# A change to a kernel

A Trainium2 kernel in raw Bass. Each change is traced through the code before it is run; then its result is given, and at the end why.

## The inputs

From the reference program:

~~~python
kernel_name = 'mk_adj_resnorm_d1_adj_512_ba9077'
_drawn_inputs = setup_inputs
def setup_inputs(seed: int = 0):
    np.random.seed(seed)
    _w = jnp.asarray
    def _rec_inputs():
        import jax
        import jax.numpy as jnp
        _gk = jax.random.key(seed)
        x = 7.22e-05 + 1 * jax.random.normal(jax.random.fold_in(_gk, 1), (128, 64, 512), jnp.float32)
        _a = jax.random.bernoulli(jax.random.fold_in(_gk, 2), 0.125, (64, 64))
        _a = jnp.logical_or(_a, jnp.swapaxes(_a, -1, -2))
        _a = jnp.logical_or(_a, jnp.eye(64, dtype=bool))
        adj = _a.astype(jnp.int32)
        return x, adj
    x, adj = _rec_inputs()
    def _L0_gnn_setup():
        import jax, jax.numpy as jnp
        import numpy as np
        LEAKY_ALPHA = 0.01
        NEG_INF = -1000000000.0
        LN_EPS = 1e-05
        def _gat_heads(x, adj, W, a):
            O = W.shape[-1]
            Wh = jnp.einsum('bnf,hfo->bhno', x, W)
            f1 = jnp.einsum('bhno,ho->bhn', Wh, a[:, :O])
            f2 = jnp.einsum('bhno,ho->bhn', Wh, a[:, O:])
            e = f1[:, :, :, None] + f2[:, :, None, :]
            e = jnp.where(e > 0, e, LEAKY_ALPHA * e)
            e = jnp.where(adj[None, None] > 0, e, NEG_INF)
            attn = jax.nn.softmax(e, axis=-1)
            return jnp.einsum('bhnm,bhmo->bhno', attn, Wh)
        key = jax.random.key(seed)
        ks = jax.random.split(key, 10)
        B, N, F_in, F_hid, H, F_out, D_ff = (8, 2048, 512, 512, 4, 512, 512)
        s = 0.05
        return {'enc_inputs': jax.random.normal(ks[0], (B, N, F_in), jnp.float32), 'adj': jax.random.randint(ks[1], (N, N), 0, 2, jnp.int32), 'W_heads': jax.random.normal(ks[2], (H, F_in, F_hid), jnp.float32) * s, 'a_heads': jax.random.normal(ks[3], (H, 2 * F_hid), jnp.float32) * s, 'W_out': jax.random.normal(ks[4], (H * F_hid, F_out), jnp.float32) * s, 'a_out': jax.random.normal(ks[5], (2 * F_out,), jnp.float32) * s, 'w1': jax.random.normal(ks[6], (F_out, D_ff), jnp.float32) * s, 'b1': jnp.zeros((D_ff,), jnp.float32), 'w2': jax.random.normal(ks[7], (D_ff, F_out), jnp.float32) * s, 'b2': jnp.zeros((F_out,), jnp.float32), 'ln_gamma': jnp.ones((F_out,), jnp.float32), 'ln_beta': jnp.zeros((F_out,), jnp.float32)}
    _L0_gnn_all = _L0_gnn_setup()
    _L0_gnn_in = {k: v for k, v in _L0_gnn_all.items() if k in ('W_heads', 'a_heads', 'W_out', 'a_out', 'w1', 'b1', 'w2', 'b2', 'ln_gamma', 'ln_beta', )}
    del _L0_gnn_all
    return {
        "x": x,
        "adj": adj,
        "L0_gnn_W_heads": _L0_gnn_in["W_heads"],
        "L0_gnn_a_heads": _L0_gnn_in["a_heads"],
        "L0_gnn_W_out": _L0_gnn_in["W_out"],
        "L0_gnn_a_out": _L0_gnn_in["a_out"],
        "L0_gnn_w1": _L0_gnn_in["w1"],
        "L0_gnn_b1": _L0_gnn_in["b1"],
        "L0_gnn_w2": _L0_gnn_in["w2"],
        "L0_gnn_b2": _L0_gnn_in["b2"],
        "L0_gnn_ln_gamma": _L0_gnn_in["ln_gamma"],
        "L0_gnn_ln_beta": _L0_gnn_in["ln_beta"],
    }
def setup_inputs(seed=0):
    import zlib
    import numpy as np
    out = dict(_drawn_inputs(seed))
    spreads = {'L0_gnn_b1': (0.0, 0.1),
     'L0_gnn_b2': (0.0, 0.1),
     'L0_gnn_ln_gamma': (1.0, 0.2),
     'L0_gnn_ln_beta': (0.0, 0.1)}
    factors = {}
    for name, (base, spread) in spreads.items():
        noise = np.random.default_rng([zlib.crc32(name.encode()), seed]).standard_normal(out[name].shape)
        drawn = base * np.exp(spread * noise) if base else spread * noise
        out[name] = jnp.asarray(drawn.astype(out[name].dtype))
    for name, factor in factors.items():
        out[name] = (out[name] * factor).astype(out[name].dtype)
    return out
~~~

## The kernel

This version passes the check below. Parts that the changes do not touch are left out, as marked.

~~~python
from contextlib import ExitStack
import numpy as np
def build(nc, x, x_t, adj, w_heads, a_heads, w_out, a_out, w1, b1, w2, b2, gamma, beta, mid, out):
    layers_block(nc, x, x_t, adj, w_heads, a_heads, w_out, a_out, mid)
    ffn_block(nc, x, w1, b1, w2, b2, gamma, beta, mid, out)
def layers_block(nc, x, x_t, adj, w_heads, a_heads, w_out, a_out, mid):
    import concourse.bass as bass
    from concourse import mybir
    F32, F32R = mybir.dt.float32, mybir.dt.float32r
    ALU, ACT = mybir.AluOpType, mybir.ActivationFunctionType
    AX = mybir.AxisListType.X
    P = 128
    N = adj.shape[0]
    NH, F, O = w_heads.shape
    FT = F // P
    OT = O // P
    CB = 4
    CP = CB // 2
    T = CB * N
    CHUNKS = x.shape[0] // T
    TILES = NH * OT
    GQ = FT * CP
    LAG = 3
# ... lines 24 to 27 left out
    with ExitStack() as ctx:
        def sb(name, shape, dt=F32):
            return ctx.enter_context(nc.sbuf_tensor(name, shape, dt))
        def sem(name):
            return ctx.enter_context(nc.semaphore(name))
        wh_hi = sb("wh_hi", [P, NH, FT, O], F32R)
        wh_lo = sb("wh_lo", [P, NH, FT, O], F32R)
        wo_hi = sb("wo_hi", [P, TILES, O], F32R)
        wo_lo = sb("wo_lo", [P, TILES, O], F32R)
        u = sb("u", [P, FT, 2 * NH])
        a_row = sb("a_row", [P, 2, O])
        x_dup = sb("x_dup", [P, F])
# ... lines 40 to 45 left out
        h_full = sb("h_full", [P, 2, T])
        h_hi = sb("h_hi", [P, RING, T], F32R)
        h_lo = sb("h_lo", [P, RING, T], F32R)
        logits = sb("logits", [P, CP, 2 * NH])
# ... lines 50 to 56 left out
        o_buf = sb("o_buf", [P, O])
# ... lines 58 to 67 left out
        limit = sb("limit", [P, N])
        def bank(name):
            return ctx.enter_context(nc.psum_tensor(name, [P, 512], F32))
# ... lines 71 to 80 stand in the diff
            sem("diag_done"), sem("spread_ps"), sem("scores_done"), sem("exps_done"))
        attn_done, attn_t_ps, attn_t_hi_done, attn_t_lo_done = (
            sem("attn_done"), sem("attn_t_ps"), sem("attn_t_hi_done"), sem("attn_t_lo_done"))
        front_step = sem("front_step")
        g_ps, g_hi_done, g_lo_done = sem("g_ps"), sem("g_hi_done"), sem("g_lo_done")
        h_ps_done, h_exp, h_min, h_elu, h_hi_done, h_lo_done, t_done = (
            sem("h_ps_done"), sem("h_exp"), sem("h_min"), sem("h_elu"), sem("h_hi_done"), sem("h_lo_done"),
            sem("t_done"))
        logits2_done, diag2_done, spread2_ps, scores2_done, exps2_done, attn2_done = (
            sem("logits2_done"), sem("diag2_done"), sem("spread2_ps"), sem("scores2_done"), sem("exps2_done"),
            sem("attn2_done"))
        attn2_t_ps, attn2_t_hi_done, attn2_t_lo_done = (
            sem("attn2_t_ps"), sem("attn2_t_hi_done"), sem("attn2_t_lo_done"))
        t_hi_done, t_lo_done, o_ps, o_exp, o_min, o_elu = (
            sem("t_hi_done"), sem("t_lo_done"), sem("o_ps"), sem("o_exp"), sem("o_min"), sem("o_elu"))
        tail_step = sem("tail_step")
        block = ctx.enter_context(nc.Block())
# ... lines 98 to 108 stand in the diff
                eng.wait_ge(what, count)
        def chunks(eng, iteration):
            iteration(0, 0, first=True, last=False)
            iteration(1, 1, first=False, last=False)
            with eng.Fori(1, CHUNKS // 2 - 1, 1) as i:
                iteration(i * 2, 0, first=False, last=False)
                iteration(i * 2 + 1, 1, first=False, last=False)
            iteration(CHUNKS - 2, 0, first=False, last=False)
            iteration(CHUNKS - 1, 1, first=False, last=True)
        @block.sync
        def _(sp):
# ... lines 120 to 139 stand in the diff
                    sp.dma_start(x_dup[half * N:(half + 1) * N, :],
                                 x[bass.ts(c * CB + b, N), :]).then_inc(x_in, 16)
            def load_x_t(c, p):
                if p == 0:
                    after(sp, attn_t_ps, c * CP)
                sp.dma_start(attn_flat[:, p * F:(p + 1) * F], x_t[bass.ts(c * CP + p, P), :])\
                    .then_inc(x_t_in, 16)
# ... lines 147 to 151 left out
            def tail(c):
                for p in range(CP):
                    sp.wait_ge(o_elu, c * CP + p + 1)
                    sp.dma_start(mid[bass.ts(c * CP + p, P), :], o_buf[:, :]).then_inc(mid_out, 16)
# ... lines 156 to 162 stand in the diff
            tail(CHUNKS - 1)
            sp.wait_ge(mid_out, 16 * CP * CHUNKS)
# ... lines 165 to 183 stand in the diff
                    pe.wait_ge(attn_done, c + 1)
                else:
                    pe.wait_ge(attn_t_lo_done, c * CP + p)
                for h in range(NH):
                    twice = attn[:, p, h, :, :].rearrange("p d n -> p (d n)")
                    last = transpose(x_ps[0][:, h * P:(h + 1) * P], twice, ident[:, :])
                last.then_inc(attn_t_ps, 1)
            def gather(c, q):
                ft, p = q // CP, q % CP
# ... lines 193 to 204 stand in the diff
                last.then_inc(g_ps, 1)
            def head(c, v):
# ... lines 207 to 223 stand in the diff
                    hh, hl = (s[:, v % RING, p * P:(p + 1) * P] for s in (h_hi, h_lo))
                    to = t_ps[par][p][:, :]
                    mm(to, hh, wo_hi[:, v, :], start=v == 0, stop=False)
                    mm(to, hh, wo_lo[:, v, :], start=False, stop=False)
                    last = mm(to, hl, wo_hi[:, v, :], start=False, stop=v == TILES - 1)
                last.then_inc(t_done, 1)
            def spread2(c, in_loop):
                pe.wait_ge(diag2_done, c + 1)
                if in_loop:
                    pe.wait_ge(g_lo_done, (c + 2) * GQ)
# ... lines 234 to 242 left out
            def attend2(c, p):
# ... lines 244 to 248 left out
                to = x_ps[1][:, :]
                mm(to, attn2_t_hi[:, p, :], t_hi[:, :], start=True, stop=False)
                mm(to, attn2_t_hi[:, p, :], t_lo[:, :], start=False, stop=False)
# ... lines 252 to 292 stand in the diff
            spread2(CHUNKS - 1, False)
            transpose_attn2(CHUNKS - 1)
            attend2(CHUNKS - 1, 0)
            attend2(CHUNKS - 1, 1)
        @block.scalar
        def _(act):
            copy, exp = ACT.Copy, ACT.Exp
            def g_round(c, q):
                ft, p = q // CP, q % CP
                if q == 0:
# ... lines 303 to 309 stand in the diff
                if b == 0:
                    after(act, g_ps, c * GQ)
                act.activation(x_split[:, b, :], x_dup[:, :], copy).then_inc(x_hi_done, 1)
# ... lines 313 to 328 left out
            def t_round(c, par, p):
# ... lines 330 to 332 left out
                act.activation(t_hi[:, :], t_ps[par][p][:, :], copy).then_inc(t_hi_done, 1)
            def out_exp(c, p):
# ... lines 335 to 337 left out
                act.activation(o_buf[:, :], x_ps[1][:, :], exp).then_inc(o_exp, 1)
            def iteration(c, par, first, last):
                for q in range(GQ):
                    g_round(c, q)
                for v in range(TILES):
# ... lines 343 to 374 stand in the diff
            attn_t_round(0, 0)
            attn_t_round(0, 1)
            chunks(act, iteration)
            c, par = CHUNKS - 1, (CHUNKS - 1) % 2
# ... lines 379 to 382 left out
            t_round(c, par, 1)
            out_exp(c, 1)
# ... lines 385 to 397 stand in the diff
                tt(attn[:, :, :, 0, :], spread_view, f1, ALU.add).then_inc(front_step, 1)
                dve.wait_ge(front_step, base + 1)
                stt(sc, sc, ALPHA, sc, ALU.mult, ALU.max).then_inc(front_step, 1)
                dve.wait_ge(front_step, base + 2)
                tt(sc, sc, limit[:, :].unsqueeze(1).to_broadcast([P, CP * NH, N]), ALU.min)\
                    .then_inc(front_step, 1)
                dve.wait_ge(front_step, base + 3)
                nc.vector.tensor_reduce(row_max[:, :], sc, AX, ALU.max).then_inc(front_step, 1)
                dve.wait_ge(front_step, base + 4)
                tt(sc, sc, row_max[:, :].unsqueeze(2).to_broadcast([P, CP * NH, N]), ALU.subtract)\
                    .then_inc(scores_done, 1)
            def normalise(c):
                base = c * 6 + 4
# ... lines 411 to 413 left out
                nc.vector.reciprocal(row_inv[:, :], row_sum[:, :]).then_inc(front_step, 1)
                dve.wait_ge(front_step, base + 2)
                inv = row_inv[:, :].unsqueeze(2).to_broadcast([P, CP * NH, N])
                tt(attn_copy, scores_g, inv, ALU.mult)
                tt(scores_g, scores_g, inv, ALU.mult).then_inc(attn_done, 1)
            def attn_t_rest(c, p):
                dve.wait_ge(attn_t_hi_done, c * CP + p + 1)
                hi, lo = (s[:, p, :, :].rearrange("p h n -> p (h n)") for s in (attn_t_hi, attn_t_lo))
                tt(lo, x_ps[0][:, :], hi.bitcast(F32), ALU.subtract).then_inc(attn_t_lo_done, 1)
            def g_rest(c, q):
                ft, p = q // CP, q % CP
# ... lines 425 to 431 stand in the diff
                dve.wait_ge(a_row_in, 16 * (NH + 1))
                after(dve, mid_out, c * CP * 16)
                after(dve, diag2_done, c)
                base = c * (2 * CP - 1 + 6)
                for k in range(2 * CP):
                    p, j = k // 2, k % 2
                    done, by = (logits2_done, 1) if k == 2 * CP - 1 else (tail_step, 1)
                    if k:
                        dve.wait_ge(tail_step, base + k)
# ... lines 441 to 443 left out
            def scores2(c):
                base = c * (2 * CP - 1 + 6) + 2 * CP - 1
# ... lines 446 to 459 left out
            def normalise2(c):
                base = c * (2 * CP - 1 + 6) + 2 * CP - 1 + 4
# ... lines 462 to 471 left out
            def attn2_t_rest(c):
                dve.wait_ge(attn2_t_hi_done, c + 1)
                hi, lo = (s[:, :, :].rearrange("p a n -> p (a n)") for s in (attn2_t_hi, attn2_t_lo))
# ... lines 475 to 479 left out
            def out_elu(c, p):
                dve.wait_ge(o_exp, c * CP + p + 1)
                ts(o_buf[:, :], o_buf[:, :], 1.0, -1.0, ALU.min, ALU.add).then_inc(o_min, 1)
                dve.wait_ge(o_min, c * CP + p + 1)
                tt(o_buf[:, :], x_ps[1][:, :], o_buf[:, :], ALU.max).then_inc(o_elu, 1)
            def iteration(c, par, first, last):
                for q in range(GQ):
                    g_rest(c, q)
                if not first:
                    logits2_of(c - 1, 1 - par)
                for v in range(TILES):
                    dve.wait_ge(h_exp, c * TILES + v + 1)
                    full = h_full[:, v % 2, :]
# ... lines 493 to 523 stand in the diff
            dve.wait_ge(limit_done, 1)
# ... lines 525 to 545 stand in the diff
            attn_t_rest(0, 1)
            chunks(dve, iteration)
            c, par = CHUNKS - 1, (CHUNKS - 1) % 2
# ... lines 549 to 557 left out
        def _(pool):
            tt = nc.gpsimd.tensor_tensor
            def x_rest(c, b):
                n = c * CB + b
                pool.wait_ge(x_hi_done, n + 1)
                rest = x_split[N:P, b, :]
# ... lines 564 to 571 stand in the diff
                last.then_inc(diag_done, 1)
            def diagonal2(c):
                pool.wait_ge(logits2_done, c + 1)
                after(pool, attn2_done, c)
                tt(attn2[:, :, :], logits2[:, 1, :].unsqueeze(2).to_broadcast([P, CP, N]),
                   node_ident[:, :].unsqueeze(1).to_broadcast([P, CP, N]), ALU.mult).then_inc(diag2_done, 1)
            def iteration(c, par, first, last):
                if not first:
                    diagonal2(c - 1)
                for v in range(TILES):
                    pool.wait_ge(h_hi_done, c * TILES + v + 1)
                    tt(h_lo[:, v % RING, :], h_full[:, v % 2, :], h_hi[:, v % RING, :].bitcast(F32),
                       ALU.subtract).then_inc(h_lo_done, 1)
                    if not last:
# ... lines 586 to 592 stand in the diff
            pool.wait_ge(const_step, 2)
            nc.gpsimd.memset(same_batch[0:N, 0:N], 1.0).then_inc(const_step, 1)
# ... lines 595 to 597 left out
            nc.gpsimd.affine_select(out=ident[:, :], in_=ident[:, :], compare_op=ALU.not_equal, fill=1.0,
                                    base=0, pattern=[[-1, P]], channel_multiplier=1)\
                .then_inc(const_step, 1)
# ... lines 601 to 606 stand in the diff
            chunks(pool, iteration)
            diagonal2(CHUNKS - 1)
def ffn_block(nc, x, w1, b1, w2, b2, gamma, beta, mid, out):
# ... lines 610 to 613 left out
    P = 128
    F, D = w1.shape
    FT, DT = F // P, D // P
    CP = 2
    T = CP * P
    CHUNKS = x.shape[0] // T
# ... lines 620 to 622 left out
    with ExitStack() as ctx:
        def sb(name, shape, dt=F32):
            return ctx.enter_context(nc.sbuf_tensor(name, shape, dt))
        def sem(name):
            return ctx.enter_context(nc.semaphore(name))
# ... lines 628 to 632 left out
        b2_row, gamma_row, beta_row = sb("b2_row", [P, F]), sb("gamma_row", [P, F]), sb("beta_row", [P, F])
# ... lines 634 to 636 left out
        ob = sb("ob", [P, CP, F])
        xb = sb("xb", [P, CP, F])
        ot_hi, ot_lo = sb("ot_hi", [P, FT, T], F32R), sb("ot_lo", [P, FT, T], F32R)
        hid = sb("hid", [P, 2, T])
        hid_hi, hid_lo = sb("hid_hi", [P, DT, T], F32R), sb("hid_lo", [P, DT, T], F32R)
# ... lines 642 to 650 stand in the diff
        ot_ps = [bank(f"ot_ps{k}") for k in range(2)]
        hid_ps = [bank(f"hid_ps{k}") for k in range(2)]
        y_ps = [bank(f"y_ps{k}") for k in range(2)]
        w_in, row_in, o_load, x_load, store = (
            sem("w_in"), sem("row_in"), [sem(f"o_load{k}") for k in range(2)],
            [sem(f"x_load{k}") for k in range(2)], [sem(f"store{p}") for p in range(CP)])
        w_hi, w_lo, eye0, eye = sem("w_hi"), sem("w_lo"), sem("eye0"), sem("eye")
        ot_ps_done, ot_hi_done, ot_lo_done = sem("ot_ps_done"), sem("ot_hi_done"), sem("ot_lo_done")
        hid_ps_done, hid_done, hid_hi_done, hid_lo_done = (
# ... lines 660 to 672 stand in the diff
            with eng.Fori(1, CHUNKS // 2 - 1, 1) as i:
                iteration(i * 2, 0, last=False)
                iteration(i * 2 + 1, 1, last=False)
            iteration(CHUNKS - 2, 0, last=False)
            iteration(CHUNKS - 1, 1, last=True)
        @block.sync
        def _(sp):
            sp.dma_start(w1_f[:, :, :], w1.rearrange("(a p) d -> p a d", p=P)).then_inc(w_in, 16)
            sp.dma_start(w2_f[:, :, :], w2.rearrange("(a p) f -> p a f", p=P)).then_inc(w_in, 16)
            sp.dma_start(b1_col[:, :], b1).then_inc(row_in, 16)
            for to, row in ((b2_row, b2), (gamma_row, gamma), (beta_row, beta)):
                sp.dma_start(to[:, :], row.partition_broadcast(P)).then_inc(row_in, 16)
            def load(c, par):
# ... lines 686 to 688 left out
                sp.dma_start(o_in[:, par, :, :], mid_v[:, bass.ds(c * CP, CP), :]).then_inc(o_load[par], 16)
                sp.dma_start(x_in[:, par, :, :], x_v[:, bass.ds(c * CP, CP), :]).then_inc(x_load[par], 16)
            def save(c):
                for p in range(CP):
                    sp.wait_ge(res_done, c * CP + p + 1)
                    sp.dma_start(out[bass.ts(c * CP + p, P), :], res[:, p, :]).then_inc(store[p], 16)
# ... lines 695 to 703 stand in the diff
        def _(pe):
            mm, transpose = nc.tensor.matmul, nc.tensor.transpose
# ... lines 706 to 713 left out
            def iteration(c, par, last, next_turn):
                for dt in range(DT):
# ... lines 716 to 718 left out
                    to = hid_ps[dt % 2][:, 0:T]
# ... lines 720 to 727 left out
                for p in range(CP):
                    after(pe, y_done, (c - 1) * CP + p + 1)
                    for dt in range(DT):
# ... lines 731 to 733 left out
                        to = y_ps[p][:, :]
# ... lines 735 to 749 left out
        def _(act):
            def ot_round(c):
                for p in range(CP):
                    act.wait_ge(ot_ps_done, c * CP + p + 1)
                    after(act, hid_ps_done, c * DT)
# ... lines 755 to 762 stand in the diff
                        .then_inc(hid_done, 1)
                    act.wait_ge(hid_done, c * DT + dt + 1)
                    if dt == 0:
                        after(act, y_ps_done, c * CP)
# ... lines 767 to 780 stand in the diff
            act.wait_ge(eye, 2)
# ... lines 782 to 787 stand in the diff
            def ot_rest(c):
                for p in range(CP):
                    dve.wait_ge(ot_hi_done, c * CP + p + 1)
# ... lines 791 to 832 stand in the diff
            dve.wait_ge(w_hi, 2)
            tt(w2_lo[:, :, :], w2_f[:, :, :], w2_hi[:, :, :].bitcast(F32), ALU.subtract).then_inc(w_lo, 1)
# ... lines 835 to 840 stand in the diff
            def sums(c, par, turn):
                for p in range(CP):
                    n = c * CP + p
                    pool.wait_ge(o_load[par], turn * 16)
                    after(pool, y_done, n - CP + 1)
                    tt(ob[:, p, :], o_in[:, par, p, :], b2_row[:, :], ALU.add).then_inc(ob_done, 1)
                    pool.wait_ge(x_load[par], turn * 16)
                    after(pool, z_done, n - CP + 1)
                    tt(xb[:, p, :], x_in[:, par, p, :], beta_row[:, :], ALU.add).then_inc(xb_done, 1)
# ... lines 850 to 858 left out
            nc.gpsimd.affine_select(out=ident[:, :], in_=ident[:, :], compare_op=ALU.not_equal, fill=1.0,
                                    base=0, pattern=[[-1, P]], channel_multiplier=1).then_inc(eye, 1)
# ... lines 861 to 892 left out
~~~

## The check

Each version is built for the chip and then run in the instruction-level simulator with its race detector on. The run must end, and the outputs must be finite and agree with the reference within bounds. A version can fail by a data race, a semaphore race, a deadlock, NaN or inf, wrong values, a read of memory that it has not written, or a refusal by the build. The simulator fills memory that was never written with NaN and refuses most reads of bytes that still belong to an earlier tile.

## Change 1, to the kernel above

~~~diff
--- before.py
+++ after.py
@@ -71,10 +71,13 @@
         t_ps = [[bank(f"t_ps{k}{p}") for p in range(CP)] for k in range(2)]
         h_ps = [bank(f"h_ps{k}") for k in range(2)]
         x_ps = [bank(f"x_ps{k}") for k in range(2)]
+        g_banks = h_ps + x_ps
         adj_in, a_row_in, stage_in = sem("adj_in"), sem("a_row_in"), [sem(f"stage_in{k}") for k in range(4)]
+        wo_in = [sem(f"wo_in{k}") for k in range(3)]
         x_in, x_t_in, mid_out = sem("x_in"), sem("x_t_in"), sem("mid_out")
         const_step, const_done, limit_done = sem("const_step"), sem("const_done"), sem("limit_done")
-        stage_hi, stage_lo, u_done = sem("stage_hi"), sem("stage_lo"), sem("u_done")
+        wh_hi_done, wh_lo_done, u_done = sem("wh_hi_done"), sem("wh_lo_done"), sem("u_done")
+        wo_hi_done, wo_lo_done = sem("wo_hi_done"), sem("wo_lo_done")
         x_hi_done, x_lo_done = sem("x_hi_done"), sem("x_lo_done")
         logits_ps, logits_sb = sem("logits_ps"), sem("logits_sb")
         diag_done, spread_ps, scores_done, exps_done = (
@@ -98,11 +101,11 @@
         attn_flat = attn[:, :, :, :, :].rearrange("p a h d n -> p (a h d n)")
         attn_g = attn[:, :, :, :, :].rearrange("p a h d n -> p (a h) d n")
         scores_g, attn_copy = attn_g[:, :, 0, :], attn_g[:, :, 1, :]
-        stage = [attn_flat[:, 0:F], o_buf[:, :], h_full[:, :, :].rearrange("p a t -> p (a t)"),
-                 attn_flat[:, F:2 * F]]
+        stage = [attn_flat[:, 0:F], attn_flat[:, F:2 * F], h_full[:, :, :].rearrange("p a t -> p (a t)"),
+                 x_dup[:, :]]
+        wo_stage = [o_buf[:, :], a_row[:, 0, :], a_row[:, 1, :]]
         tiles = [(w_heads[h, ft * P:(ft + 1) * P, :], wh_hi[:, h, ft, :], wh_lo[:, h, ft, :])
                  for h in range(NH) for ft in range(FT)]
-        tiles += [(w_out[k * P:(k + 1) * P, :], wo_hi[:, k, :], wo_lo[:, k, :]) for k in range(TILES)]
         HEAD_TILES = NH * FT
         def after(eng, what, count):
             if not isinstance(count, int) or count > 0:
@@ -120,20 +123,17 @@
             for half in range(2):
                 sp.dma_start(adj_i[half * N:(half + 1) * N, :], adj).then_inc(adj_in, 16)
             for i, (source, _, _) in enumerate(tiles):
-                if i < HEAD_TILES and i % FT == 0:
+                if i % FT == 0:
                     h = i // FT
                     after(sp, u_done, 2 * FT * h)
                     sp.dma_start(a_row[:, :, :].rearrange("p a o -> p (a o)"),
                                  a_heads[h:h + 1, :].partition_broadcast(P)).then_inc(a_row_in, 16)
                 if i >= 4:
-                    sp.wait_ge(stage_lo, i - 3)
-                    if i - 4 < HEAD_TILES:
-                        sp.wait_ge(u_done, 2 * (i - 3))
+                    sp.wait_ge(wh_lo_done, i - 3)
+                    sp.wait_ge(u_done, 2 * (i - 3))
                 sp.dma_start(stage[i % 4], source).then_inc(stage_in[i % 4], 16)
+            sp.wait_ge(wh_lo_done, HEAD_TILES)
             sp.wait_ge(u_done, 2 * HEAD_TILES)
-            sp.dma_start(a_row[:, :, :].rearrange("p a o -> p (a o)"),
-                         a_out[0:1, :].partition_broadcast(P)).then_inc(a_row_in, 16)
-            sp.wait_ge(stage_lo, len(tiles))
             def load_x(c, b):
                 after(sp, x_lo_done, c * CB + b)
                 for half in range(2):
@@ -156,7 +156,11 @@
             def iteration(c, par, first, last):
                 if not last:
                     front(c + 1)
-                if not first:
+                if first:
+                    sp.wait_ge(wo_lo_done, TILES)
+                    sp.dma_start(a_row[:, :, :].rearrange("p a o -> p (a o)"),
+                                 a_out[0:1, :].partition_broadcast(P)).then_inc(a_row_in, 16)
+                else:
                     tail(c - 1)
             front(0)
             chunks(sp, iteration)
@@ -165,19 +169,17 @@
         @block.tensor
         def _(pe):
             mm, transpose = nc.tensor.matmul, nc.tensor.transpose
-            def logits_of(c, p):
-                if p == 0:
-                    pe.wait_ge(x_t_in, (c + 1) * CP * 16)
-                    after(pe, g_lo_done, c * GQ - 1)
-                else:
-                    pe.wait_ge(logits_sb, c * CP + p)
-                for ft in range(FT):
-                    last = mm(x_ps[0][:, 0:2 * NH], attn_flat[:, p * F + ft * P:p * F + (ft + 1) * P], u[:, ft, :],
-                              start=ft == 0, stop=ft == FT - 1)
+            def logits_of(c):
+                pe.wait_ge(x_t_in, (c + 1) * CP * 16)
+                after(pe, g_lo_done, c * GQ - 1)
+                for p in range(CP):
+                    for ft in range(FT):
+                        last = mm(x_ps[0][:, p * 2 * NH:(p + 1) * 2 * NH],
+                                  attn_flat[:, p * F + ft * P:p * F + (ft + 1) * P], u[:, ft, :],
+                                  start=ft == 0, stop=ft == FT - 1)
                 last.then_inc(logits_ps, 1)
             def spread(c):
                 pe.wait_ge(diag_done, c + 1)
-                pe.wait_ge(logits_sb, c * CP + CP)
                 mm(x_ps[0][:, :], same_batch[:, :], scores_g, start=True, stop=True).then_inc(spread_ps, 1)
             def transpose_attn(c, p):
                 if p == 0:
@@ -193,12 +195,14 @@
                 if q == 0:
                     pe.wait_ge(attn_t_lo_done, c * CP + CP)
                     pe.wait_ge(x_lo_done, (c + 1) * CB)
-                elif q == 1:
+                if q < 2:
+                    after(pe, h_elu, c * TILES - 1 + q)
+                elif q == 3:
                     after(pe, o_elu, (c - 1) * CP)
-                else:
-                    pe.wait_ge(g_lo_done, c * GQ + q - 1)
+                elif q > 3:
+                    pe.wait_ge(g_lo_done, c * GQ + q - 3)
                 for b in range(2):
-                    to = x_ps[q % 2][:, b * T:(b + 1) * T]
+                    to = g_banks[q % 4][:, b * T:(b + 1) * T]
                     xb = x_split[:, 2 * p + b, ft * P:(ft + 1) * P]
                     mm(to, xb, attn_t_hi[:, p, :, b * N:(b + 1) * N], start=True, stop=False)
                     last = mm(to, xb, attn_t_lo[:, p, :, b * N:(b + 1) * N], start=False, stop=True)
@@ -207,17 +211,21 @@
                 h, ot = v // OT, v % OT
                 after(pe, h_elu, c * TILES + v - 1)
                 to = h_ps[v % 2][:, 0:T]
+                if v == 1:
+                    pe.wait_ge(g_lo_done, (c + 1) * GQ)
                 for ft in range(FT):
                     if v == 0:
-                        pe.wait_ge(g_lo_done, c * GQ + (ft + 1) * CP)
+                        pe.wait_ge(g_lo_done, c * GQ + max((ft + 1) * CP, 5))
                     w_hi = wh_hi[:, h, ft, ot * P:(ot + 1) * P]
                     w_lo = wh_lo[:, h, ft, ot * P:(ot + 1) * P]
                     mm(to, w_hi, g_hi[:, h, ft, :], start=ft == 0, stop=False)
                     mm(to, w_hi, g_lo[:, h, ft, :], start=False, stop=False)
                     last = mm(to, w_lo, g_hi[:, h, ft, :], start=False, stop=ft == FT - 1)
                 last.then_inc(h_ps_done, 1)
-            def add_out(c, par, v):
+            def add_out(c, par, v, first=False):
                 pe.wait_ge(h_lo_done, c * TILES + v + 1)
+                if first:
+                    pe.wait_ge(wo_lo_done, v + 1)
                 if v == 0:
                     after(pe, t_lo_done, (c - 1) * CP)
                 for p in range(CP):
@@ -252,41 +260,38 @@
                 mm(to, attn2_t_lo[:, p, :], t_hi[:, :], start=False, stop=True).then_inc(o_ps, 1)
             def iteration(c, par, first, last):
                 for q in range(GQ):
+                    if q in (0, 2, 5) and not first:
+                        add_out(c - 1, 1 - par, TILES - LAG + q // 2, isinstance(c, int) and c == 1)
                     gather(c, q)
-                    if q in (1, 3, 5) and not first:
-                        add_out(c - 1, 1 - par, TILES - LAG + q // 2)
                 for v in range(TILES):
                     head(c, v)
                     if v >= LAG:
-                        add_out(c, par, v - LAG)
+                        add_out(c, par, v - LAG, first)
                     if not first:
                         if v == 1:
                             spread2(c - 1, True)
-                        if v == 5:
+                        if v == 7:
                             transpose_attn2(c - 1)
-                        if v == 7:
+                        if v == 9:
                             attend2(c - 1, 0)
-                        if v == 9:
+                        if v == 12:
                             attend2(c - 1, 1)
                     if not last:
                         if v == 1:
-                            logits_of(c + 1, 0)
-                        if v == 3:
-                            logits_of(c + 1, 1)
-                        if v == 6:
+                            logits_of(c + 1)
+                        if v == 5:
                             spread(c + 1)
-                        if v == 11:
+                        if v == 12:
                             transpose_attn(c + 1, 0)
-                        if v == 13:
+                        if v == 14:
                             transpose_attn(c + 1, 1)
             pe.wait_ge(u_done, 2 * HEAD_TILES)
             pe.wait_ge(const_done, 1)
-            logits_of(0, 0)
-            logits_of(0, 1)
+            logits_of(0)
             spread(0)
             transpose_attn(0, 0)
             transpose_attn(0, 1)
-            pe.wait_ge(stage_lo, len(tiles))
+            pe.wait_ge(wh_lo_done, HEAD_TILES)
             chunks(pe, iteration)
             for v in range(TILES - LAG, TILES):
                 add_out(CHUNKS - 1, (CHUNKS - 1) % 2, v)
@@ -303,7 +308,7 @@
                     after(act, h_ps_done, c * TILES)
                 act.wait_ge(g_ps, c * GQ + q + 1)
                 to = g_hi[:, :, ft, p * P:(p + 1) * P].rearrange("p h (b n) -> p b h n", b=2)
-                act.activation(to, x_ps[q % 2][:, :].rearrange("p (b h n) -> p b h n", b=2, h=NH), copy)\
+                act.activation(to, g_banks[q % 4][:, :].rearrange("p (b h n) -> p b h n", b=2, h=NH), copy)\
                     .then_inc(g_hi_done, 1)
             def x_round(c, b):
                 act.wait_ge(x_in, (c * CB + b + 1) * 32)
@@ -343,32 +348,46 @@
                     act.wait_ge(h_ps_done, c * TILES + v + 1)
                     after(act, h_lo_done, c * TILES + v - 1)
                     act.activation(h_full[:, v % 2, :], h_ps[v % 2][:, 0:T], exp).then_inc(h_exp, 1)
-                    if not first:
-                        if v == 3:
+                    if first:
+                        wo_round(v)
+                        if v > 0 and v + 2 < TILES:
+                            act.wait_ge(wo_lo_done, v)
+                            load_wo(v + 2)
+                    else:
+                        if v == 4:
                             exps2(c - 1)
-                        if v == 6:
+                        if v == 8:
                             attn2_t_round(c - 1)
                             t_round(c - 1, 1 - par, 0)
-                        if v == 8:
+                        if v == 10:
                             out_exp(c - 1, 0)
                             t_round(c - 1, 1 - par, 1)
-                        if v == 10:
+                        if v == 13:
                             out_exp(c - 1, 1)
                     if not last:
                         if v in (1, 3, 5, 7):
                             x_round(c + 1, v // 2)
                         if v == 9:
                             exps(c + 1)
-                        if v == 12:
+                        if v == 13:
                             attn_t_round(c + 1, 0)
-                        if v == 14:
+                        if v == 15:
                             attn_t_round(c + 1, 1)
                     act.wait_ge(h_elu, c * TILES + v + 1)
                     after(act, t_done, c * TILES + v - LAG)
                     act.activation(h_hi[:, v % RING, :], h_full[:, v % 2, :], copy).then_inc(h_hi_done, 1)
+            def load_wo(k):
+                act.dma_start(wo_stage[k % 3], w_out[k * P:(k + 1) * P, :]).then_inc(wo_in[k % 3], 16)
+            def wo_round(k):
+                act.wait_ge(wo_in[k % 3], 16 * (k // 3 + 1))
+                act.activation(wo_hi[:, k, :], wo_stage[k % 3], copy).then_inc(wo_hi_done, 1)
+            load_wo(0)
             for i, (_, hi, _) in enumerate(tiles):
                 act.wait_ge(stage_in[i % 4], 16 * (i // 4 + 1))
-                act.activation(hi, stage[i % 4], copy).then_inc(stage_hi, 1)
+                act.activation(hi, stage[i % 4], copy).then_inc(wh_hi_done, 1)
+            act.wait_ge(u_done, 2 * HEAD_TILES)
+            load_wo(1)
+            load_wo(2)
             for b in range(CB):
                 x_round(0, b)
             exps(0)
@@ -385,13 +404,14 @@
         @block.vector
         def _(dve):
             tt, ts, stt = nc.vector.tensor_tensor, nc.vector.tensor_scalar, nc.vector.scalar_tensor_tensor
-            def logits_out(c, p):
-                dve.wait_ge(logits_ps, c * CP + p + 1)
+            def logits_out(c):
+                dve.wait_ge(logits_ps, c + 1)
                 after(dve, diag_done, c)
-                nc.vector.tensor_copy(logits[:, p, :], x_ps[0][:, 0:2 * NH]).then_inc(logits_sb, 1)
+                nc.vector.tensor_copy(logits[:, :, :].rearrange("p a k -> p (a k)"),
+                                      x_ps[0][:, 0:CP * 2 * NH]).then_inc(logits_sb, 1)
             def scores(c):
                 dve.wait_ge(spread_ps, c + 1)
-                dve.wait_ge(logits_sb, (c + 1) * CP)
+                dve.wait_ge(logits_sb, c + 1)
                 spread_view = x_ps[0][:, :].rearrange("p (a h n) -> p a h n", a=CP, h=NH)
                 f1 = logits[:, :, 0:NH].unsqueeze(3).to_broadcast([P, CP, NH, N])
                 sc, base = scores_g, c * 6
@@ -425,7 +445,7 @@
                 dve.wait_ge(g_hi_done, c * GQ + q + 1)
                 hi, lo = (s[:, :, ft, p * P:(p + 1) * P].rearrange("p h (b n) -> p b h n", b=2)
                           for s in (g_hi, g_lo))
-                tt(lo, x_ps[q % 2][:, :].rearrange("p (b h n) -> p b h n", b=2, h=NH), hi.bitcast(F32),
+                tt(lo, g_banks[q % 4][:, :].rearrange("p (b h n) -> p b h n", b=2, h=NH), hi.bitcast(F32),
                    ALU.subtract).then_inc(g_lo_done, 1)
             def logits2_of(c, par):
                 dve.wait_ge(t_done, (c + 1) * TILES)
@@ -493,31 +513,33 @@
                     ts(full, full, 1.0, -1.0, ALU.min, ALU.add).then_inc(h_min, 1)
                     dve.wait_ge(h_min, c * TILES + v + 1)
                     tt(full, h_ps[v % 2][:, 0:T], full, ALU.max).then_inc(h_elu, 1)
-                    if not first:
-                        if v == 2:
+                    if first:
+                        dve.wait_ge(wo_hi_done, v + 1)
+                        tt(wo_lo[:, v, :], wo_stage[v % 3], wo_hi[:, v, :].bitcast(F32), ALU.subtract)\
+                            .then_inc(wo_lo_done, 1)
+                    else:
+                        if v == 3:
                             scores2(c - 1)
-                        if v == 4:
+                        if v == 5:
                             normalise2(c - 1)
-                        if v == 6:
+                        if v == 8:
                             attn2_t_rest(c - 1)
                             t_rest(c - 1, 1 - par, 0)
-                        if v == 8:
+                        if v == 10:
                             out_elu(c - 1, 0)
                             t_rest(c - 1, 1 - par, 1)
-                        if v == 10:
+                        if v == 13:
                             out_elu(c - 1, 1)
                     if not last:
                         if v == 2:
-                            logits_out(c + 1, 0)
-                        if v == 4:
-                            logits_out(c + 1, 1)
+                            logits_out(c + 1)
                         if v == 7:
                             scores(c + 1)
                         if v == 10:
                             normalise(c + 1)
-                        if v == 12:
+                        if v == 13:
                             attn_t_rest(c + 1, 0)
-                        if v == 14:
+                        if v == 15:
                             attn_t_rest(c + 1, 1)
             dve.wait_ge(adj_in, 32)
             ts(limit[:, :], adj_i[:, :], 0.0, OPEN, ALU.is_gt, ALU.mult).then_inc(limit_done, 1)
@@ -525,21 +547,17 @@
             ts(limit[:, :], limit[:, :], MASKED, None, ALU.add).then_inc(limit_done, 1)
             dve.wait_ge(limit_done, 2)
             nc.vector.memset(attn2_bd[:, :, :], 0.0)
-            for i, (_, hi, lo) in enumerate(tiles):
+            for i in range(HEAD_TILES):
+                h, ft = i // FT, i % FT
                 dve.wait_ge(stage_in[i % 4], 16 * (i // 4 + 1))
-                if i < HEAD_TILES:
-                    h, ft = i // FT, i % FT
-                    dve.wait_ge(a_row_in, 16 * (h + 1))
-                    for j in range(2):
-                        after(dve, u_done, 2 * i + j - 1)
-                        nc.vector.tensor_tensor_reduce(
-                            out=h_ps[j][:, :], in0=stage[i % 4], in1=a_row[:, j, :], scale=1.0, scalar=0.0,
-                            op0=ALU.mult, op1=ALU.add, accum_out=u[:, ft, j * NH + h:j * NH + h + 1])\
-                            .then_inc(u_done, 1)
-                dve.wait_ge(stage_hi, i + 1)
-                tt(lo, stage[i % 4], hi.bitcast(F32), ALU.subtract).then_inc(stage_lo, 1)
-            logits_out(0, 0)
-            logits_out(0, 1)
+                dve.wait_ge(a_row_in, 16 * (h + 1))
+                for j in range(2):
+                    after(dve, u_done, 2 * i + j - 1)
+                    nc.vector.tensor_tensor_reduce(
+                        out=h_ps[j][:, :], in0=stage[i % 4], in1=a_row[:, j, :], scale=1.0, scalar=0.0,
+                        op0=ALU.mult, op1=ALU.add, accum_out=u[:, ft, j * NH + h:j * NH + h + 1])\
+                        .then_inc(u_done, 1)
+            logits_out(0)
             scores(0)
             normalise(0)
             attn_t_rest(0, 0)
@@ -564,8 +582,8 @@
                 tt(rest, x_dup[N:P, :], rest.bitcast(F32), ALU.subtract).then_inc(x_lo_done, 1)
                 pool.wait_ge(x_lo_done, n + 1)
             def diagonal(c):
-                pool.wait_ge(logits_sb, (c + 1) * CP)
-                pool.wait_ge(logits_ps, (c + 1) * CP)
+                pool.wait_ge(logits_sb, c + 1)
+                pool.wait_ge(logits_ps, c + 1)
                 for p in range(CP):
                     last = tt(attn[:, p, :, 0, :], logits[:, p, NH:2 * NH].unsqueeze(2).to_broadcast([P, NH, N]),
                               node_ident[:, :].unsqueeze(1).to_broadcast([P, NH, N]), ALU.mult)
@@ -586,7 +604,7 @@
                         if v in (2, 4, 6, 8):
                             pool.wait_ge(h_lo_done, c * TILES + v + 1)
                             x_rest(c + 1, v // 2 - 1)
-                        if v == 5:
+                        if v == 3:
                             diagonal(c + 1)
             nc.gpsimd.memset(same_batch[:, :], 0.0).then_inc(const_step, 1)
             nc.gpsimd.memset(ident[:, :], 0.0).then_inc(const_step, 1)
@@ -601,6 +619,10 @@
             pool.wait_ge(const_step, 5)
             tt(node_ident[:, :], ident[:, 0:N], ident[:, N:P], ALU.add).then_inc(const_done, 1)
             pool.wait_ge(const_done, 1)
+            for i, (_, hi, lo) in enumerate(tiles):
+                pool.wait_ge(wh_hi_done, i + 1)
+                tt(lo, stage[i % 4], hi.bitcast(F32), ALU.subtract).then_inc(wh_lo_done, 1)
+            pool.wait_ge(wh_lo_done, HEAD_TILES)
             for b in range(CB):
                 x_rest(0, b)
             diagonal(0)
@@ -642,9 +664,10 @@
         y = sb("y", [P, CP, F])
         z = sb("z", [P, CP, F])
         res = sb("res", [P, CP, F])
-        stats = sb("stats", [P, 2, 6])
-        moments = sb("moments", [P, 2, 2])
-        spread = sb("spread_b", [P, 2, 2])
+        stats = sb("stats", [P, 2, CP, 6])
+        moments = sb("moments", [P, 2, CP, 2])
+        std = sb("std", [P, 2, CP])
+        inv_std = sb("inv_std", [P, 2, CP])
         eps = sb("eps", [P, 1])
         def bank(name):
             return ctx.enter_context(nc.psum_tensor(name, [P, 512], F32))
@@ -660,13 +683,15 @@
             sem("hid_ps_done"), sem("hid_done"), sem("hid_hi_done"), sem("hid_lo_done"))
         y_ps_done, ob_done, xb_done = sem("y_ps_done"), sem("ob_done"), sem("xb_done")
         y_done, mean_done, std_done, z_done = sem("y_done"), sem("mean_done"), sem("std_done"), sem("z_done")
-        mean2_done, std2_done, res_done, norm_step = (
-            sem("mean2_done"), sem("std2_done"), sem("res_done"), sem("norm_step"))
-        aggr_turn = sem("aggr_turn")
+        mean2_done, std2_done, res_done = sem("mean2_done"), sem("std2_done"), sem("res_done")
+        stats_done, inv_done = [sem(f"stats_done{k}") for k in range(2)], [sem(f"inv_done{k}") for k in range(2)]
+        scaled, aggr_turn = sem("scaled"), sem("aggr_turn")
         block = ctx.enter_context(nc.Block())
         def after(eng, what, count):
             if not isinstance(count, int) or count > 0:
                 eng.wait_ge(what, count)
+        def first_of(c):
+            return isinstance(c, int) and c == 0
         def chunks(eng, iteration):
             iteration(0, 0, last=False)
             iteration(1, 1, last=False)
@@ -695,9 +720,11 @@
             def iteration(c, par, last):
                 if not last:
                     load(c + 1, 1 - par)
-                save(c)
+                if not first_of(c):
+                    save(c - 1)
             load(0, 0)
             chunks(sp, iteration)
+            save(CHUNKS - 1)
             for p in range(CP):
                 sp.wait_ge(store[p], 16 * CHUNKS)
         @block.tensor
@@ -755,8 +782,13 @@
                     act.activation(ot_hi[:, :, p * P:(p + 1) * P],
                                    ot_ps[p][:, :].rearrange("p (f n) -> p f n", f=FT), ACT.Copy)\
                         .then_inc(ot_hi_done, 1)
+            def deviation(c, k, ready, done):
+                act.wait_ge(ready, (c + 1) * CP)
+                act.activation(std[:, k, :], moments[:, k, :, 1], ACT.Sqrt, bias=eps[:, :]).then_inc(done, 1)
             def iteration(c, par, last):
                 for dt in range(DT):
+                    if dt == 2 and not first_of(c):
+                        deviation(c - 1, 0, mean_done, std_done)
                     act.wait_ge(hid_ps_done, c * DT + dt + 1)
                     after(act, hid_lo_done, c * DT + dt - 1)
                     act.activation(hid[:, dt % 2, :], hid_ps[dt % 2][:, 0:T], ACT.Relu, bias=b1_col[:, dt:dt + 1])\
@@ -767,14 +799,8 @@
                     act.activation(hid_hi[:, dt, :], hid[:, dt % 2, :], ACT.Copy).then_inc(hid_hi_done, 1)
                 if not last:
                     ot_round(c + 1)
-                for p in range(CP):
-                    n = c * CP + p
-                    act.wait_ge(mean_done, n + 1)
-                    act.activation(spread[:, 0, 0:1], moments[:, 0, 1:2], ACT.Sqrt, bias=eps[:, :])\
-                        .then_inc(std_done, 1)
-                    act.wait_ge(mean2_done, n + 1)
-                    act.activation(spread[:, 1, 0:1], moments[:, 1, 1:2], ACT.Sqrt, bias=eps[:, :])\
-                        .then_inc(std2_done, 1)
+                if not first_of(c):
+                    deviation(c - 1, 1, mean2_done, std2_done)
             act.wait_ge(w_in, 32)
             act.activation(w1_hi[:, :, :], w1_f[:, :, :], ACT.Copy).then_inc(w_hi, 1)
             act.activation(w2_hi[:, :, :], w2_f[:, :, :], ACT.Copy).then_inc(w_hi, 1)
@@ -782,6 +808,8 @@
             act.wait_ge(row_in, 64)
             ot_round(0)
             chunks(act, iteration)
+            deviation(CHUNKS - 1, 0, mean_done, std_done)
+            deviation(CHUNKS - 1, 1, mean2_done, std2_done)
         @block.vector
         def _(dve):
             tt, ts, stt = nc.vector.tensor_tensor, nc.vector.tensor_scalar, nc.vector.scalar_tensor_tensor
@@ -791,42 +819,48 @@
                     hi, lo = (s[:, :, p * P:(p + 1) * P] for s in (ot_hi, ot_lo))
                     tt(lo, ot_ps[p][:, :].rearrange("p (f n) -> p f n", f=FT), hi.bitcast(F32), ALU.subtract)\
                         .then_inc(ot_lo_done, 1)
-            def norms(c, p):
-                n = c * CP + p
-                base = n * 5
-                dve.wait_ge(y_ps_done, n + 1)
-                dve.wait_ge(ob_done, n + 1)
-                tt(y[:, p, :], y_ps[p][:, :], ob[:, p, :], ALU.add).then_inc(y_done, 1)
-                dve.wait_ge(y_done, n + 1)
-                nc.vector.bn_stats(stats[:, 0, :], y[:, p, :]).then_inc(norm_step, 1)
-                dve.wait_ge(norm_step, base + 1)
+            def moments_of(c, k, source, step, ready):
+                for p in range(CP):
+                    dve.wait_ge(step, c * CP + p + 1)
+                    nc.vector.bn_stats(stats[:, k, p, :], source[:, p, :]).then_inc(stats_done[k], 1)
+                dve.wait_ge(stats_done[k], (c + 1) * CP)
                 dve.sem_inc(aggr_turn, 1)
-                nc.vector.bn_aggr(moments[:, 0, :], stats[:, 0, :]).then_inc(mean_done, 1)
-                dve.wait_ge(mean_done, n + 1)
-                stt(z[:, p, :], y[:, p, :], moments[:, 0, 0:1], gamma_row[:, :], ALU.subtract, ALU.mult)\
-                    .then_inc(norm_step, 1)
-                dve.wait_ge(std_done, n + 1)
-                nc.vector.reciprocal(spread[:, 0, 1:2], spread[:, 0, 0:1]).then_inc(norm_step, 1)
-                dve.wait_ge(norm_step, base + 3)
-                dve.wait_ge(xb_done, n + 1)
-                stt(z[:, p, :], z[:, p, :], spread[:, 0, 1:2], xb[:, p, :], ALU.mult, ALU.add)\
-                    .then_inc(z_done, 1)
-                dve.wait_ge(z_done, n + 1)
-                nc.vector.bn_stats(stats[:, 1, :], z[:, p, :]).then_inc(norm_step, 1)
-                dve.wait_ge(norm_step, base + 4)
-                dve.sem_inc(aggr_turn, 1)
-                nc.vector.bn_aggr(moments[:, 1, :], stats[:, 1, :]).then_inc(mean2_done, 1)
-                dve.wait_ge(std2_done, n + 1)
-                nc.vector.reciprocal(spread[:, 1, 1:2], spread[:, 1, 0:1]).then_inc(norm_step, 1)
-                dve.wait_ge(norm_step, base + 5)
-                after(dve, store[p], c * 16)
-                ts(res[:, p, :], z[:, p, :], moments[:, 1, 0:1], spread[:, 1, 1:2], ALU.subtract, ALU.mult)\
-                    .then_inc(res_done, 1)
+                for p in range(CP):
+                    nc.vector.bn_aggr(moments[:, k, p, :], stats[:, k, p, :]).then_inc(ready, 1)
+            def inverse(c, k, done):
+                dve.wait_ge(done, c + 1)
+                nc.vector.reciprocal(inv_std[:, k, :], std[:, k, :]).then_inc(inv_done[k], 1)
+                dve.wait_ge(inv_done[k], c + 1)
+            def norms(c, last):
+                for p in range(CP):
+                    dve.wait_ge(y_ps_done, c * CP + p + 1)
+                    dve.wait_ge(ob_done, c * CP + p + 1)
+                    tt(y[:, p, :], y_ps[p][:, :], ob[:, p, :], ALU.add).then_inc(y_done, 1)
+                moments_of(c, 0, y, y_done, mean_done)
+                for p in range(CP):
+                    dve.wait_ge(mean_done, c * CP + p + 1)
+                    stt(z[:, p, :], y[:, p, :], moments[:, 0, p, 0:1], gamma_row[:, :], ALU.subtract,
+                        ALU.mult).then_inc(scaled, 1)
+                inverse(c, 0, std_done)
+                for p in range(CP):
+                    dve.wait_ge(xb_done, c * CP + p + 1)
+                    dve.wait_ge(scaled, c * CP + p + 1)
+                    stt(z[:, p, :], z[:, p, :], inv_std[:, 0, p:p + 1], xb[:, p, :], ALU.mult, ALU.add)\
+                        .then_inc(z_done, 1)
+                moments_of(c, 1, z, z_done, mean2_done)
+                if not last:
+                    ot_rest(c + 2)
+                inverse(c, 1, std2_done)
+                for p in range(CP):
+                    after(dve, store[p], c * 16)
+                    dve.wait_ge(mean2_done, c * CP + p + 1)
+                    ts(res[:, p, :], z[:, p, :], moments[:, 1, p, 0:1], inv_std[:, 1, p:p + 1],
+                       ALU.subtract, ALU.mult).then_inc(res_done, 1)
             def iteration(c, par, last):
-                if not last:
-                    ot_rest(c + 1)
-                for p in range(CP):
-                    norms(c, p)
+                if first_of(c):
+                    ot_rest(1)
+                else:
+                    norms(c - 1, last)
             nc.vector.memset(eps[:, :], EPS).then_inc(eye, 1)
             dve.wait_ge(w_hi, 1)
             tt(w1_lo[:, :, :], w1_f[:, :, :], w1_hi[:, :, :].bitcast(F32), ALU.subtract).then_inc(w_lo, 1)
@@ -835,6 +869,7 @@
             dve.wait_ge(row_in, 64)
             ot_rest(0)
             chunks(dve, iteration)
+            norms(CHUNKS - 1, True)
         @block.gpsimd
         def _(pool):
             tt = nc.gpsimd.tensor_tensor
~~~

### Trace

**1. Hunks in order.**
- `g_banks = h_ps + x_ps`; new semaphores `wo_in[3]`, `wh_*_done`, `wo_*_done`.
- Stage slots become the two halves of `attn_flat`, `h_full` and `x_dup`. `wo_stage` is `o_buf` and the two halves of `a_row`.
- SP: only the 16 head tiles are staged; the `a_out` load moves into iteration 0.
- PE: `logits_of` merges both p; `spread` loses a wait; `gather` rotates over four banks; `head` and `add_out` get new waits; slots move.
- ACT and DVE: the same slot moves, w_out split inside iteration 0, one `logits_out`.
- Pool: `diagonal` goes to v=3; Pool now makes `wh_lo`.
- FFN: `stats`, `moments`, `std`, `inv_std` per p; norms run one chunk late; `deviation` on ACT; `save` is delayed.

**2. Head staging.** Sizes: F=O=512, N=64, T=256, FT=4, NH=4, CP=2, TILES=16, GQ=8, CHUNKS=32. `attn_flat` has 2·4·2·64=1024 columns, so two halves of 512; `h_full` flattens to 512. For i=4, SP waits `wh_lo_done`≥1 and `u_done`≥2. Pool's subtract waits `wh_hi_done`≥1, so ACT, DVE and Pool have all read slot 0. Last, i=15 waits for 12 and 24. Each slot has its own DMA semaphore, so increments of different slots do not mix. Pool touches SBUF only. `x_dup` and `attn_flat` are reloaded only after `wh_lo_done`≥16 and `u_done`≥32. `h_full` is next written by ACT after `h_ps_done`, and PE enters `chunks` only after `wh_lo_done`≥16.

**3. w_out staging.** Tile 0 goes to `o_buf`, which no head tile uses. Tiles 1 and 2 go to `a_row` after ACT's `u_done`≥32, so every reduction has read it. At v=1 ACT waits `wo_lo_done`≥1 and loads tile 3 into slot 0, where tile 0 was. At v=13 it waits for 13 and loads 15 over 12. `wo_in[k % 3]` is awaited at 16·(k//3+1), one DMA in flight per slot.

Can this cycle? ACT at v emits exp, then `wo_round(v)`, then waits for DVE's tile v-1. DVE at v emits `h_elu`, then waits `wo_hi_done`≥v+1. ACT waits `h_elu` only after `wo_round`. No cycle.

PE reads `wo_*` in `add_out`: tiles 0 to 12 in iteration 0 wait `wo_lo_done`≥v+1, and 13 to 15 in c=1 pass `c == 1`. All first reads are covered. `a_out` overwrites `a_row` after `wo_lo_done`≥16, and `logits2_of(0)` waits `a_row_in`≥80. SP runs `front(1)` first, which the other engines serve within iteration 0. `out_exp(0,0)` writes `o_buf` behind `o_ps`, which PE signals after the c=1 waits on all 16 tiles.

**4. Gather banks.** q=0,4 use `h_ps[0]`, q=1,5 `h_ps[1]`, q=2,6 `x_ps[0]`, q=3,7 `x_ps[1]`. For c=1, q=0 waits `h_elu`≥15 (v=14 used `h_ps[0]`) and q=1 waits 16 (v=15). For c=0 DVE's scratch writes end before PE's `u_done`≥32. q=2 follows `attn_t_lo_done`≥2(c+1), awaited at q=0, the last reader of `x_ps[0]`. q=3 waits `o_elu`≥2(c-1), the last use of `x_ps[1]`. q=4 waits `g_lo_done`≥8c+1 and q=7 waits 8c+4, each the bank's previous reader; DVE's read is behind `g_hi_done`, so ACT's is too.

**5. Heads after gathers.** Does `head(c,0)` overwrite `h_ps[0]` while q=4 is being read? Its first wait is 8c+max(2,5)=8c+5, which is q=4 finished. `head(c,1)` waits 8c+8, covering q=5. `logits_of(c+1)` waits (c+1)·8-1, which is q=6 on `x_ps[0]`. `spread2` waits for all eight, covering q=7.

**6. Logits.** Two groups share one bank: columns 0:8 then 8:16, each with `start`. The Trainium skill's PSUM page says the second start clears bits, not data. Group 0 is finished by then, so its values stay. `last.then_inc` follows the final matmul, and the same skill says matmuls complete in program order. `logits_out` copies 16 columns. `diagonal` waits `logits_sb` and `logits_ps` at c+1 before overwriting `attn`, so both halves of x_t are already read. Does `spread` miss its lost wait? `diag_done` is behind `logits_sb`, hence behind DVE's read of `x_ps[0]`.

**7. Slots in a middle iteration.**
- Front: PE logits v=1, DVE copy v=2, Pool diagonal v=3, PE spread v=5, DVE scores v=7, ACT exps v=9, DVE normalise v=10, PE transpose v=12, ACT and DVE v=13, PE v=14, ACT and DVE v=15.
- Second layer: DVE logits2 before v=0, Pool diagonal2, PE v=1, DVE v=3, ACT v=4, DVE v=5, PE v=7, ACT and DVE v=8, PE v=9, ACT and DVE v=10, PE v=12, ACT and DVE v=13.

Where ACT and DVE share a v, ACT emits its part before waiting `h_elu`, and DVE has already given `h_elu`. `head(v)` needs only the elu of v-2, so PE does not block on the same v. `add_out` of 13, 14, 15 falls at q=0,2,5 (q//2=0,1,2), before `logits2_of` needs `t_done`≥16c. ACT's h_hi at the next v=0 needs `t_done`≥16c-3, tile 12, already issued at v=15. No cycle is visible.

**8. FFN order.** DVE: iteration 0 runs `ot_rest(1)`; iteration c runs `norms(c-1)`, which contains `ot_rest(c+1)`; the last omits it, and `norms(31, True)` follows. Every chunk 0 to 31 is split once. ACT: `deviation(c-1,0)` precedes the wait at dt=2 and needs only `mean_done`. `ot_round(c+1)` precedes `deviation(c-1,1)`, while DVE emits mean2 before `ot_rest(c+1)` and waits std2 after it. No cycle.

Pool's loop order is left out. If `sums(c)` precedes the hid_lo of chunk c, it needs `z_done` of c-1, hence deviation at dt=2. ACT's dt=0 and 1 need `hid_lo_done` 4c-1 and 4c, the previous chunk's, so it reaches dt=2. The opposite placement is looser.

SP loads c+1 before `save(c-1)`, so transposes do not wait on the save. `res` of c-1 waits for store c-2, issued one iteration earlier.

**9. FFN small buffers.** `mean_done` counts two per chunk and deviation waits (c+1)·2. `std_done` counts one per chunk, matched by c+1. Could `bn_aggr` of c overwrite `moments` that ACT reads? `inverse(c-1)` waited `std_done` first. Could ACT overwrite `std` too early? It needs `mean_done` of c, issued after `inv_done[k]`≥c. `stats`, `scaled`, `z_done`, `mean2_done` and `inv_done` each have an explicit wait before their reader, as the Trainium skill's Vector page demands for same-engine reads. `moments[:, k, :, 1]` is [128,2] with step 2, matching `std[:, k, :]`. `ob` and `xb` reuse stays behind `y_done` and `z_done`.

**10. Space.** Growth is some tens of bytes per partition and a few semaphores; `g_banks` adds no bank.

**11. Weighing.** No fault was found. The riskiest new access is `head(c,0)` writing `h_ps[0]` after gather q=4, closed by `max((ft + 1) * CP, 5)`. The remaining doubt lies in left-out waits, such as Pool's FFN loop. The forecast is a pass.

Verdict before the run: it passes the check (chance of passing: 84 in 100).

### Result

The version passed the check.

## Why change 1 passed

A near version deadlocked:

~~~text
DeadlockException: Deadlock detected!
simulate(): machine quiescent with 8 timeline(s) still parked — deadlock:
  Core 0: ACT waits for PE, PE waits for SP, SP waits for DVE, DVE waits for ACT.
  The program has branches, so an instruction said to be still to come may never run.
  Core 0: ACT is stuck at I-6680 (EventSemaphore, just before kernel.py:780): ot_ps_done (Sem171) is 4 and must be >= 5. PE I-6153 (Matmult, kernel.py:736) would add 1, but comes 4 instructions after I-6149, where PE is stuck; 7 more instructions would add to it.
[cut]
~~~

From that version to this one:

~~~diff
--- before.py
+++ after.py
@@ -721,7 +721,9 @@
                 if not last:
                     load(c + 1, 1 - par)
-                save(c)
+                if not first_of(c):
+                    save(c - 1)
             load(0, 0)
             chunks(sp, iteration)
+            save(CHUNKS - 1)
             for p in range(CP):
                 sp.wait_ge(store[p], 16 * CHUNKS)
~~~

The fragile place is SP's queue in the FFN, because change 1 makes DVE run `norms(c - 1, last)` in iteration c, with `ot_rest(c + 2)` inside `norms`, ahead of `res`.

The near version kept `save(c)`. In iteration 0 SP issues `load(1, 1)`, then waits in `save(0)` for `res_done`≥1, ahead of `load(2, 0)`. DVE produces that `res` only in `norms(0, last)`, after `ot_rest(2)`, which needs ACT's `ot_round(2)`. ACT therefore waits for `ot_ps_done`≥2·2+0+1=5, for PE to transpose chunk 2, which SP has not loaded. This is the message's cycle: `ot_ps_done (Sem171) is 4 and must be >= 5`, ACT for PE, PE for SP, SP for DVE, DVE for ACT. The exact DVE wait is not printed in the cut message; `ot_rest(2)` is the likely one.

With `if not first_of(c):` and `save(c - 1)`, iteration 0 saves nothing, so iteration 1 issues `load(2, 0)` before `save(0)`. Later `load(c + 1, ...)` stands behind `save(c - 2)`, whose norms need chunk c at most, already loaded. The final `save(CHUNKS - 1)` stores the remaining chunk.

The old kernel could keep `save(c)`: DVE ran `norms(c, p)` in iteration c, needing only chunk c+1, loaded just before. The rule comes from the code and the message: an in-order queue must not wait for a result that needs a later entry of that queue.

On a chip. No chip run of this version is shown, and a pass in the simulator leaves that open.

The trace in hindsight. The forecast was right. Step 8 decided it: it followed `ot_rest`, `ot_round`, both `deviation` calls and SP's load against `save(c-1)`. Its SP line is true but incomplete: it does not test `load(c + 1, ...)` against the earlier `save(c - 2)`, the edge that needs `res` of chunk c-2 and chunk c's load. Step 11 put the greatest risk in the `h_ps[0]` reuse, whereas the near version failed at the save.

Step 8's Pool order rested on left-out lines, argued both ways; the pass settles that doubt for the simulator only.

To carry over. When a stage is delayed by one iteration, recheck every queue that waits for its result: what the delayed stage needs must be issued on that queue before the wait, including waits left from earlier iterations.
